# A change to a kernel

A Trainium2 kernel in raw Bass. Each change is traced through the code before it is run; then its result is given, and at the end why.

## The inputs

The reference program's inputs, by name, type and shape:

~~~text
L0_attn_h: float32 [2, 1024, 512]
L0_attn_Wq_c: float32 [512, 128]
L0_attn_Wq_up: float32 [128, 2048]
L0_attn_Wk: float32 [512, 128]
L0_attn_Wv: float32 [512, 128]
L0_attn_W_comp: float32 [8192, 128]
L0_attn_q_norm_w: float32 [128]
L0_attn_k_norm_w: float32 [128]
L0_attn_sink: float32 [16]
L0_attn_Wg: float32 [4, 512, 512]
L0_attn_Wo: float32 [2048, 512]
L0_ffn_wq_gate: int32 [1408, 512]
L0_ffn_s_gate: float32 [1408]
L0_ffn_wq_up: int32 [1408, 512]
L0_ffn_s_up: float32 [1408]
L0_ffn_wq_down: int32 [512, 1408]
L0_ffn_s_down: float32 [512]
L0_c: float32 [2, 512]
L0_wmod: float32 [512, 3072]
~~~

## The kernel

This version passes the check below. Parts that the changes do not touch are left out, as marked.

~~~python
from collections import namedtuple
from contextlib import ExitStack
import concourse.bass as bass
from concourse import mybir
F32 = mybir.dt.float32
F32R = mybir.dt.float32r
U32 = mybir.dt.uint32
I32 = mybir.dt.int32
ALU = mybir.AluOpType
ACT = mybir.ActivationFunctionType
AX = mybir.AxisListType
P = 128
BATCH, SEQ, C = 2, 1024, 512
KC = C // P
TILES = BATCH * SEQ // P
TPB = SEQ // P
CHUNK = 4
CHUNKS = TILES // CHUNK
W = CHUNK * P
H, D, M = 16, 128, 16
HALF = 32
NB = SEQ // M
HG = 4
# ... lines 24 to 30 left out
HB = HID // P
EARLY = 5
AHEAD_WEIGHTS = 2
# ... lines 34 to 42 left out
R = P // 2
K_LOW, K_TAKE, K_INSIDE, K_CMASK = 0, R, 2 * R, 2 * R + 2 * P
SLIDE = NB - NB // TPB
K_PERSIST = K_CMASK + HG * (NB + SLIDE)
# ... lines 47 to 51 left out
def token_rows(x, tile, half):
    first = tile * P + half * R
    rows = x[bass.ds(first, R), :] if not isinstance(tile, int) else x[first:first + R, :]
    return rows.rearrange("(n m) c -> m n c", m=M)
def half_rows(half):
    return slice(half * R, (half + 1) * R)
def build_program(nc, x_in, W_qkv, Wq_up, W_comp, q_w, k_w, sink, W_go,
                  wq_blocks, s_blocks, s_down, cond, wmod, table, out):
    with ExitStack() as whole:
        def sb(scope, name, shape, dt=F32):
            return scope.enter_context(nc.sbuf_tensor(name, shape, dt))
        banks = whole.enter_context(nc.psum_tensor("banks", [P, 8, 512], F32))
        bank = [banks[:, i] for i in range(8)]
        x_mid = nc.dram_tensor("x_mid", [TILES * P, C], F32, kind="Internal").ap()
        dram = lambda name, shape: nc.dram_tensor(name, shape, F32, kind="Internal").ap()
        q_parts = dram("q_parts", [TILES, P, 2, P])
        k_parts = dram("k_parts", [P, 2, BATCH * (TPB + 1) * P])
        v_parts = dram("v_parts", [BATCH * (TPB + 1) * P, 2, P]), dram("v_steps", [TILES * P, 2, P])
# ... lines 70 to 72 left out
        x_tok = x_in.rearrange("b t c -> (b t) c")
        out_tok = out.rearrange("b t c -> (b t) c")
        identity = sb(whole, "identity", [P, P])
        ident = identity[:]
        arena = sb(whole, "arena", [P, 2 * EARLY * C])
# ... lines 78 to 83 left out
        row = sb(whole, "row", [P, BATCH, C])
# ... lines 85 to 88 left out
        for name in ("stat", "var", "rs", "z_done", "tr_mm"):
            norm[name] = whole.enter_context(nc.semaphore("g_" + name))
# ... lines 91 to 96 left out
            norm["hT"] = (sb(after, "hT_even", [P, 2, KC, W], F32R), late_hT)
        w_in = [whole.enter_context(nc.semaphore(f"w_in{h}")) for h in range(AHEAD_WEIGHTS)]
        norm["h_hi"], norm["h_lo"] = (whole.enter_context(nc.semaphore(n)) for n in ("g_h_hi", "g_h_lo"))
        hi_early = whole.enter_context(nc.semaphore("hi_early"))
        mid_out = [whole.enter_context(nc.semaphore(f"mid_out{slot}")) for slot in range(2)]
        with ExitStack() as attn:
            kons = sb(attn, "kons", [P, K_PERSIST])
# ... lines 104 to 106 left out
            with ExitStack() as first:
                own = projection_buffers(sb, first)
            fold = sb(attn, "fold", [P, H, 2, C], F32R)
            wup = sb(attn, "wup", [P, 2, H * D], F32R)
            ga = sb(attn, "ga", [P, BATCH, C])
            with ExitStack() as folding:
                go_raw = sb(folding, "go_raw", [P, 4, 2 * C])
                go = sb(folding, "go", [P, 4, 2, 2 * C], F32R)
                raw_up = sb(folding, "raw_up", [P, H * D])
            with ExitStack() as scope:
                buffers = attention_buffers(sb, scope)
                sem = semaphores(nc, scope)
                front, units = front_programs(
                    sem, banks, bank, own, x_tok, W_qkv, W_comp, W_go, Wq_up, q_w, k_w, sink, cond, wmod, s_down, table, kons,
                    ident, csil, arena, q_parts, k_parts, v_parts, ck_parts, ckq_parts, sinkb, sink_e, fold, ga, wup, modT2,
                    row, norm["z"], go_raw, go, raw_up)
                attention = attention_programs(
                    sem, buffers, units, banks, bank, x_tok, x_mid, q_parts, k_parts, v_parts, ck_parts, ckq_parts, table,
# ... lines 125 to 147 left out
        with ExitStack() as scope:
            sb(scope, "feed_forward", [P, 2 * HB * WB + 2 * 2 * KC * W + W + 4 * W])
            ffn_block(nc, scope, sb, bank, x_mid, out_tok, ident, arena, xs_ffn, xs_in, wq_words, sg, row,
                      modT2, inexact, norm, w_hi, w_lo, w_in, hi_early, mid_out, gus)
Programs = namedtuple("Programs", "sync scalar vector gpsimd tensor")
Units = namedtuple("Units", "load_rest stored late_in rope_in sink_steps up_lo go_lo f_lo sd_done unit high low")
def semaphores(nc, scope, prefix=""):
# ... lines 155 to 159 left out
    def sem(name):
        made.append(nc.alloc_semaphore(prefix + name))
        return made[-1]
    return sem
# ... lines 164 to 170 stand in the diff
UNIT_BANK = (2, 3, 6, 7)
UNIT_FREE = (7, 8, 11, 12)
KV = 2 * D
def projection_buffers(sb, scope):
# ... lines 175 to 185 stand in the diff
        kr=([P, CHUNK], F32), kw_col=([P, 1], F32), qw_col=([P, 1], F32), kqw=([P, 1], F32), kw_row=([P, D], F32),
# ... lines 187 to 226 stand in the diff
        "go_hi", "go_lo", "f_mm", "f_hi", "f_lo", "cols_mm", "gate_mm", "gate_step", "row_step",
        "rows_done", "cols_done"))
    up_hi, up_lo, kqw_done, ckq_hi, ckq_lo = map(sem, ("up_hi", "up_lo", "kqw_done", "ckq_hi", "ckq_lo"))
    keys4 = banks[:, 5:7].rearrange("p b (t n) -> p (b t) n", n=KV)[:, :, 0:D]
    values4 = banks[:, 5:7].rearrange("p b (t n) -> p (b t) n", n=KV)[:, :, D:KV]
# ... lines 232 to 255 stand in the diff
                         W_comp[:, piece * PER_PIECE * KC:(piece + 1) * PER_PIECE * KC]).then_inc(comp_in[piece], 16)
        for b in range(BATCH):
# ... lines 258 to 292 stand in the diff
        repeat_rows(act, csil, silu_rows, rows_done)
        act.dma_start(ident, table[:, K_IDENT:K_IDENT + P]).then_inc(table_in, 16)
        act.dma_start(qw_col[:], q_w.rearrange("(p a) -> p a", a=1)).then_inc(small_in, 16)
        act.dma_start(kw_col[:], k_w.rearrange("(p a) -> p a", a=1)).then_inc(small_in, 16)
# ... lines 297 to 352 stand in the diff
        def fold_high(g):
            act.wait_ge(f_mm, 4 * (g + 1))
            if g == 0:
                act.wait_ge(comp_mm, 1)
            for f in range(HG):
# ... lines 358 to 402 stand in the diff
        act.activation(ck_sq[:], bank[1][:, 0:P], ACT.Square, accum_out=cs1[:, 0:1]).then_inc(ck_act, 1)
        act.wait_ge(ck_pe, 2)
        act.activation(ckT[:], bank[2][:, 0:P], ACT.Copy).then_inc(ck_act, 1)
        act.activation(ckq[:, :, 0], bank[2][:, 0:P].rearrange("p (b n) -> p b n", b=BATCH), ACT.Copy,
                       scale=qw_col[:, 0:1]).then_inc(ckq_hi, 1)
        act.wait_ge(ck_act, 3)
        for b in range(BATCH):
            for half in range(2):
                last = act.activation(ck_dup[:, b, half], ckT[:, b * NB:(b + 1) * NB], ACT.Copy)
        last.then_inc(ck_act, 1)
        go_high(4)
# ... lines 414 to 416 left out
        for n in range(5, STEPS):
            go_high(n)
            if n == 5:
                act.wait_ge(ck_dve, 3)
                act.dma_start(ck_parts.rearrange("b p a n -> p b a n"), ck_pad[:].bitcast(F32)
                              ).then_inc(zero_stored, 16)
                act.wait_ge(ckq_lo, 1)
                act.dma_start(ckq_parts.rearrange("b p a n -> p b a n"), ckq[:].bitcast(F32)).then_inc(zero_stored, 16)
            if n % 4 == 3:
                fold_high(n // 4 - 1)
    def vector(dve):
        dve.memset(zeros[:].bitcast(F32), 0.0).then_inc(zeroed, 1)
# ... lines 429 to 471 stand in the diff
        dve.tensor_tensor(kqw[:], kw_col[:], qw_col[:], ALU.mult).then_inc(kqw_done, 1)
        dve.tensor_scalar(sink_e[:], sinkb[:], SINK_LIMIT, None, ALU.min).then_inc(sink_steps, 1)
        def go_low(n):
            dve.wait_ge(go_hi, n + 1)
            dve.tensor_tensor(go[:, n % 4, 1], go_raw[:, n % 4], go[:, n % 4, 0].bitcast(F32), ALU.subtract).then_inc(go_lo, 1)
        def fold_low(g):
            for f in range(HG):
# ... lines 479 to 504 stand in the diff
        last.then_inc(sd_done, 1)
        dve.wait_ge(ck_pool, 2)
        dve.tensor_scalar(ck_nd[:], bank[1][:, 0:P], cs1[:, 1:2], None, ALU.mult).then_inc(ck_dve, 1)
        dve.wait_ge(ck_dve, 1)
        dve.tensor_tensor(ck_nd[:], ck_nd[:], kw_row[:], ALU.mult).then_inc(ck_dve, 1)
        dve.wait_ge(ckq_hi, 1)
        dve.scalar_tensor_tensor(ckq[:, :, 1], bank[2][:, 0:P].rearrange("p (b n) -> p b n", b=BATCH), qw_col[:, 0:1],
                                 ckq[:, :, 0].bitcast(F32), ALU.mult, ALU.subtract).then_inc(ckq_lo, 1)
        go_low(4)
        dve.wait_ge(ck_act, 5)
        dve.tensor_tensor(ck_pad[:, :, 1], bank[3][:, 0:BATCH * P].rearrange("p (b n) -> p b n", b=BATCH),
                          ck_pad[:, :, 0].bitcast(F32), ALU.subtract).then_inc(ck_dve, 1)
        for n in range(5, STEPS):
            go_low(n)
            if n % 4 == 3:
                fold_low(n // 4 - 1)
    def gpsimd(pool):
        pool.wait_ge(zeroed, 3)
        def inverse_deviation(c):
            pool.wait_ge(var_done, CHUNK * (c + 1))
            if c:
                pool.wait_ge(z_done, CHUNK * c)
            pool.tensor_scalar(rstd[:, :, 0], meanvar[:, :, 1], 1.0, LN_EPS, ALU.mult, ALU.add).then_inc(rstd_done, 1)
# ... lines 528 to 544 stand in the diff
            x = kn[:, c % 2]
            pool.tensor_tensor(ropa[:], x[:, :, 0:2 * HALF], rope[:, :, 0:2 * HALF], ALU.mult).then_inc(k_rope1, 1)
            pool.tensor_tensor(ropb[:, :, 0:HALF], x[:, :, HALF:2 * HALF],
                               rope[:, :, 2 * HALF:3 * HALF], ALU.mult).then_inc(k_rope1, 1)
# ... lines 549 to 562 stand in the diff
        pool.tensor_tensor(cs1[:, 1:2], cs1[:, 1:2], minus_half[:, 0:1], ALU.pow).then_inc(ck_pool, 1)
    def tensor(pe):
        def transpose(c):
            pe.wait_ge(z_done, CHUNK * (c + 1))
            if c:
# ... lines 568 to 575 stand in the diff
            else:
                pe.wait_ge(q_lo, c)
            for k in range(KC):
                pe.wait_ge(h_done, KC * c + k + 1)
                last = pe.matmul(bank[4][:], raw_qc[:, k], hT[:, k, c * CHUNK:(c + 1) * CHUNK].rearrange("p t n -> p (t n)"),
                                 start=(k == 0), stop=(k == KC - 1))
            last.then_inc(qc_mm, 1)
        def key_value(c):
            if c:
                pe.wait_ge(k_scaled, c)
                pe.wait_ge(v_copied, c)
            for t in range(CHUNK):
                for k in range(KC):
                    last = pe.matmul(bank[5 + t // 2][:, (t % 2) * KV:(t % 2 + 1) * KV], hT[:, k, c * CHUNK + t], raw_kv[:, k],
                                     start=(k == 0), stop=(k == KC - 1))
            last.then_inc(kv_mm, 1)
        def key(c):
            pe.wait_ge(k_rope, c + 1)
            if c:
                pe.wait_ge(k_lo, c)
            for t in range(CHUNK):
                last = pe.transpose(bank[7][:, t * P:(t + 1) * P], kn[:, c % 2, t], ident)
            last.then_inc(kT_mm, 1)
        def columns(place, section):
            for q in range(KC):
                n = KC * place + q
                for k in range(KC):
                    last = pe.matmul(bank[1][:, 2 * n:2 * n + 2], section[:, k, q * P:(q + 1) * P], csil[:, k],
                                     start=(k == 0), stop=(k == KC - 1))
            return last
# ... lines 606 to 614 left out
        for n in range(WARM):
            pe.matmul(bank[7][:, 0:2 * P], zeros[:, 0], zeros[:].rearrange("p a n -> p (a n)"), start=True, stop=True)
        pe.wait_ge(csil_done, 1)
        pe.wait_ge(shift_in, 16)
        wide_columns(bank[5], first_two[:, 0])
        pe.wait_ge(scale_in, 16)
        wide_columns(bank[6], first_two[:, 1]).then_inc(mod_mm, 1)
# ... lines 622 to 636 stand in the diff
            pe.wait_ge(comp_in[m // PER_PIECE], 16)
            for k in range(KC):
                last = pe.matmul(bank[0][:, 0:P].rearrange("p (t n) -> p t n", n=PER), comp_raw[:, m, k],
                                 halves[:, k, :, m * PER:(m + 1) * PER], start=(m == 0 and k == 0), stop=(m == M - 1 and k == KC - 1))
            if m == M - 1:
                last.then_inc(comp_mm, 1)
        def fold_step(n):
            g, i = n // 4, n % 4
            pe.wait_ge(go_lo, n + 1)
            if n == 0:
                pe.wait_ge(k_scaled, CHUNKS)
                pe.wait_ge(v_copied, CHUNKS)
                pe.wait_ge(k_lo, CHUNKS)
                pe.wait_ge(gate_out, 2)
            for f in range(HG):
# ... lines 652 to 656 left out
                for u, (a, b) in enumerate(((0, 0), (0, 1), (1, 0))):
                    last = pe.matmul(bank[fold_bank(g) + f][:], go[:, n % 4, a, f * P:(f + 1) * P], go[:, n % 4, b, C:2 * C],
                                     start=(i == 0 and u == 0), stop=(i == 3 and u == 2))
            last.then_inc(f_mm, 1)
        def gate_rows(n, arrived, count):
            pe.wait_ge(arrived, count)
# ... lines 663 to 682 stand in the diff
        pe.transpose(bank[1][:, 0:P], ck_raw[:], ident).then_inc(ck_pe, 1)
        fold_step(1)
        pe.wait_ge(ck_dve, 2)
        pe.transpose(bank[2][:, 0:P], ck_nd[:], ident).then_inc(ck_pe, 1)
        fold_step(2)
        pe.wait_ge(ck_act, 4)
        for b in range(BATCH):
            last = pe.transpose(bank[3][:, b * P:(b + 1) * P], ck_dup[:, b].rearrange("p h n -> p (h n)"), ident)
# ... lines 691 to 702 left out
    def unit_high(act, f):
        act.wait_ge(unit_mm, f + 1)
        act.activation(fold[:, H - HG + f, 0], bank[UNIT_BANK[f]][:], ACT.Copy).then_inc(f_hi, 1)
# ... lines 706 to 717 left out
        last = act.activation(silu_rows[:, :, b * SHARE:(b + 1) * SHARE], csil[:, :, b:b + 1].broadcast_to([P, KC, SHARE]),
                              ACT.Copy)
    last.then_inc(done, 1)
def gate_steps(dve, products, sign, mag, gate, step):
    dve.tensor_scalar(sign, products, 0.0, 2.0, ALU.is_ge, ALU.mult).then_inc(step, 1)
    dve.tensor_scalar(mag, products, -1.0, None, ALU.mult).then_inc(step, 1)
    dve.wait_ge(step, 2)
    dve.tensor_scalar(sign, sign, -1.0, None, ALU.add).then_inc(step, 1)
    dve.scalar_tensor_tensor(mag, products, 0.25, mag, ALU.max, ALU.max).then_inc(step, 1)
    dve.wait_ge(step, 4)
    for b in range(BATCH):
        own = slice(b * SHARE, (b + 1) * SHARE)
        for share in range(BATCH):
            dve.tensor_tensor(gate[share * SHARE:(share + 1) * SHARE, b], sign[own], mag[own], ALU.mult).then_inc(step, 1)
    dve.wait_ge(step, 4 + BATCH * BATCH)
# ... lines 733 to 749 left out
    for part in (over_raw, over_go, over_up, opening):
# ... lines 751 to 753 left out
def attention_programs(sem, buffers, units, banks, bank, x_tok, x_mid, q_parts, k_parts, v_parts, ck_parts, ckq_parts, table, kons,
# ... lines 755 to 758 left out
     v_st, ss, rq, exponent, epsilon, qn, ropb, qT) = (buffers[n] for n in (
         "logits cs prob ws wr cmx csm crs squares_w flag ones pp both aoT y_t x_t pc q_st rope_st k_st v_st "
         "ss rq exponent epsilon qn ropb2 qT").split())
# ... lines 762 to 770 left out
    s = {n: sem("a_" + n) for n in names}
    Q, T, O, Y = bank[4:8]
    T_COMP, T_PROBS = bank[2:4]
    S = banks[:, 0:2].rearrange("p b (u n) -> p (b u) n", n=KEYS)
# ... lines 775 to 827 left out
    def tensor(pe):
# ... lines 829 to 835 left out
        def query(g):
            if opening(g, 0):
                units.unit(pe, 0)
                pe.wait_ge(units.up_lo, 1)
                pe.wait_ge(units.f_lo, 2 * HG + 1)
            if opening(g, 3):
                units.unit(pe, 3)
            wait(pe, f"q_in{g.tile_slot}", g.loaded())
            wait(pe, "q_sc", g.n(1))
            cols = slice(g.j * WG, (g.j + 1) * WG)
            three(Q[:], [((q_st[:, g.tile_slot, 0], q_st[:, g.tile_slot, 1]), (wup[:, 0, cols], wup[:, 1, cols]))]
                  ).then_inc(s["q_mm"], 1)
            for c, f in ((0, 1), (1, 2)):
                if opening(g, c):
                    units.unit(pe, f)
# ... lines 851 to 952 left out
    def scalar(act):
        def out_high(g):
            wait(act, "cv_mm", g.n())
            wait(act, "wp_mm", g.n(2))
            act.activation(by_head(aoT[:, g.slot, 0]), by_unit(O[:]), ACT.Copy).then_inc(s["ao_hi"], 1)
# ... lines 958 to 1030 left out
    def vector(dve):
# ... lines 1032 to 1034 left out
        def compressed_logits(g):
            wait(dve, "sc_mm", g.n())
            wait(dve, "c_sub", g.n(4))
            first = SLIDE if g.starts_batch else NB - g.blocks
# ... lines 1039 to 1139 left out
            dve.tensor_tensor(norm["hT"][0][:, 1, k], full[k % 2], norm["hT"][0][:, 0, k].bitcast(F32), ALU.subtract
                              ).then_inc(norm["h_lo"], 1)
# ... lines 1142 to 1214 left out
            pool.tensor_scalar(norm["rstd"][:], norm["meanvar"][:, :, 1], 1.0, LN_EPS, ALU.mult, ALU.add).then_inc(norm["rs"], 1)
            pool.wait_ge(norm["rs"], 1)
            pool.tensor_tensor(norm["rstd"][:], norm["rstd"][:], norm["minus_half"][:], ALU.pow).then_inc(norm["rs"], 1)
        steps(pool, (3, masked_high), (0, square_sum), (0, rsqrt), (2, compressed_less_max), (5, add_tile),
              (2, over_sum_last), (0, rotate), (2, compressed_over_sum), (0, rotate_rest), after={1: first_deviation})
    def sync(sp):
# ... lines 1221 to 1254 left out
        def load_x(t, slot):
            for half in range(2):
                sp.dma_start(x_t[half_rows(half), slot], token_rows(x_tok, t, half)).then_inc(s[f"x_in{slot}"], 16)
# ... lines 1258 to 1302 left out
def ffn_block(nc, scope, sb, bank, x_mid, out_tok, ident, arena, xs, x_in, wq_words, sg, row, modT, inexact,
              norm, w_hi, w_lo, w_in, hi_early, mid_out, gus):
    sem = semaphores(nc, scope, "g_")
# ... lines 1306 to 1308 left out
    z, stats, meanvar, rstd, minus_half, minus_zero = (norm[n] for n in (
        "z", "stats", "meanvar", "rstd", "minus_half", "minus_zero"))
    stat, var, rs, z_done, tr_mm = (norm[n] for n in ("stat", "var", "rs", "z_done", "tr_mm"))
    hfull, hT = norm["hfull"], norm["hT"]
# ... lines 1313 to 1315 left out
    w_in = w_in + [sem(f"w_in{h}") for h in range(AHEAD_WEIGHTS, HB)]
# ... lines 1317 to 1327 left out
        for slot in range(2):
# ... lines 1329 to 1348 left out
        for slot in range(2):
# ... lines 1350 to 1377 left out
        def transpose(c, k):
            pe.wait_ge(z_done, CHUNK * (c + 1))
            for t in range(CHUNK):
                last = pe.transpose(channel_bank(c, k)[:, t * P:(t + 1) * P], z[:, t, k * P:(k + 1) * P], ident)
            last.then_inc(tr_mm, 1)
# ... lines 1383 to 1417 left out
    def _(act):
        def channels(c, k):
            n, b = KC * c + k, c // (CHUNKS // BATCH)
            act.wait_ge(tr_mm, n + 1)
            if c >= 2:
                act.wait_ge(gu_mm, HB * (c - 1))
            if n:
                act.wait_ge(h_lo, n)
            act.activation(hT[c % 2][:, 0, k], channel_bank(c, k)[:], ACT.Identity, scale=modT[:, KC + k, b:b + 1],
                           bias=modT[:, k, b:b + 1]).then_inc(h_hi, 1)
            act.activation(hfull[:], channel_bank(c, k)[:], ACT.Identity, scale=modT[:, KC + k, b:b + 1],
                           bias=modT[:, k, b:b + 1]).then_inc(h_hi, 1)
# ... lines 1430 to 1433 left out
        for c in range(CHUNKS):
            for h in range(HB):
# ... lines 1436 to 1441 left out
                act.activation(gu[:, n % 2], GU[2 * (n % 2)][:], ACT.Silu,
                               scale=sg[:, 0, h:h + 1]).then_inc(silued, 1)
# ... lines 1444 to 1450 left out
    def _(dve):
# ... lines 1452 to 1469 left out
        def normal(c, tiles):
            dve.wait_ge(rs, 2 * (c + 1))
            if c:
                dve.wait_ge(tr_mm, KC * c)
            for t in tiles:
                if c >= 1:
                    dve.wait_ge(y2, CHUNK * (c - 1))
                dve.tensor_scalar(z[:, t], xs[:, c % 2, t], meanvar[:, t, 0:1], rstd[:, t:t + 1],
                                  ALU.subtract, ALU.mult).then_inc(z_done, 1)
# ... lines 1479 to 1612 left out
~~~

## The check

Each version is built for the chip and then run in the instruction-level simulator with its race detector on. The run must end, and the outputs must be finite and agree with the reference within bounds. A version can fail by a data race, a semaphore race, a deadlock, NaN or inf, wrong values, a read of memory that it has not written, or a refusal by the build. The simulator fills memory that was never written with NaN and refuses most reads of bytes that still belong to an earlier tile.

## Change 1, to the kernel above

~~~diff
--- before.py
+++ after.py
@@ -164,7 +164,6 @@
 WARM = 32
 PIECES_COMP = 4
 PER_PIECE = M // PIECES_COMP
-LAST_KEY = 4
 SHARE = P // BATCH
 STEPS = 16
 GATE_BANK = (4, 3)
@@ -175,11 +174,13 @@
     under_fold = dict(hT=([P, KC, TILES, P], F32), comp_raw=([P, M, KC, D], F32))
     under_wup = dict(raw_qkv=([P, KC, P + KV], F32), ksq=([P, CHUNK, D], F32), kn=([P, 2, CHUNK, D], F32),
                      rope_all=([P, TPB * P], F32))
-    under_ga = dict(q_out=([P, CHUNK, 2, P], F32R))
-    beside_go = dict(gap=([P, 4 * 2 * C + 2 * 2 * 2 * C], F32), mod_cols=([P, 2, KC, C], F32))
-    under_raw_up = dict(v_out=([P, CHUNK, 2, 2, P], F32R))
+    q_half, v_half, k_half = ([P, CHUNK, 2, P], F32R), ([P, CHUNK, 2, 2, P], F32R), ([P, 2, CHUNK, P], F32R)
+    under_ga = dict(q_even=q_half)
+    under_go_raw = dict(x_late=([P, 2, CHUNK, C], F32))
+    under_go = dict(gap=([P, 2 * 2 * 2 * C], F32), q_odd=q_half, v_odd=v_half, k_odd=k_half)
+    under_raw_up = dict(v_even=v_half)
     beyond = dict(
-        k_out=([P, 2, CHUNK, P], F32R), v32=([P, BATCH * (TPB + 1), P], F32), v_less=([P, CHUNK, P], F32),
+        k_even=k_half, v32=([P, BATCH * (TPB + 1), P], F32), v_less=([P, CHUNK, P], F32),
         zeros=([P, 2, P], F32R), ropa=([P, CHUNK, 2 * HALF], F32), ropb=([P, CHUNK, 2 * HALF], F32), sdrow=([P, C], F32),
         ccol=([P, KC, BATCH], F32), modT=([P, 2 * KC, BATCH], F32), stats=([P, CHUNK, 6], F32),
         meanvar=([P, CHUNK, 2], F32), rstd=([P, CHUNK, 1], F32), minus_half=([P, CHUNK], F32), kss=([P, CHUNK], F32),
@@ -187,40 +188,43 @@
         ck_raw=([P, P], F32), ck_sq=([P, P], F32), ck_nd=([P, D], F32), ck_dup=([P, BATCH, 2, NB], F32), cs1=([P, 2], F32),
         ck_pad=([P, BATCH, 2, P], F32R), ckT=([P, BATCH * NB], F32), ckq=([P, BATCH, 2, NB], F32R))
     made = {}
-    for part in (under_fold, under_wup, under_ga, beside_go, under_raw_up, beyond):
+    for part in (under_fold, under_wup, under_ga, under_go_raw, under_go, under_raw_up, beyond):
         for name, (shape, dt) in part.items():
             made[name] = sb(scope, name, shape, dt)
     return made
 def front_programs(sem, banks, bank, own, x_tok, W_qkv, W_comp, W_go, Wq_up, q_w, k_w, sink, cond, wmod,
                    s_down, table, kons, ident, csil, arena, q_parts, k_parts, v_parts, ck_parts, ckq_parts,
                    sinkb, sink_e, fold, ga, wup, modT2, row, rows4, go_raw, go, raw_up):
-    (hT, comp_raw, raw_qkv, ksq, kn, rope_all, q_out, v_out, k_out, v32, v_less, zeros, ropa, ropb, sdrow,
+    (hT, comp_raw, raw_qkv, ksq, kn, rope_all, x_late, v32, v_less, zeros, ropa, ropb, sdrow,
      ccol, modT, stats, meanvar, rstd, minus_half, kss, kr, kw_col, qw_col, kqw, kw_row, ck_raw, ck_sq, ck_nd, ck_dup,
      cs1, ck_pad, ckT, ckq) = (own[n] for n in (
-         "hT comp_raw raw_qkv ksq kn rope_all q_out v_out k_out v32 v_less zeros ropa ropb sdrow ccol "
+         "hT comp_raw raw_qkv ksq kn rope_all x_late v32 v_less zeros ropa ropb sdrow ccol "
          "modT stats meanvar rstd minus_half kss kr kw_col qw_col kqw kw_row ck_raw ck_sq ck_nd ck_dup cs1 "
          "ck_pad ckT ckq").split())
     first_two = comp_raw[:, M // 2:].rearrange("p m k d -> p (m k d)").rearrange("p (n k c) -> p n k c", n=2, k=KC)
     raw_qc, raw_kv = raw_qkv[:, :, 0:P], raw_qkv[:, :, P:]
     TWO = 2 * KC * C
-    xs = arena[:, 0:TWO].rearrange("p (s t c) -> p s t c", s=2, t=CHUNK)
+    x_soon = arena[:, 0:TWO].rearrange("p (s t c) -> p s t c", s=2, t=CHUNK)
+    xs = x_soon[:, 0], x_soon[:, 1], x_late[:, 0], x_late[:, 1]
     silu_rows = arena[:, TWO:TWO + KC * P].rearrange("p (k n) -> p k n", k=KC)
     mod_two = arena[:, 0:TWO].rearrange("p (n k c) -> p n k c", n=2, k=KC)
-    mod_cols = own["mod_cols"]
+    q_out, v_out, k_out = ((own[name + "_even"], own[name + "_odd"]) for name in "qvk")
     gates, sign, mag = rows4[:, 0:2], rows4[:, 2], rows4[:, 3]
     table_in, rope_in, mod_in, w_in, small_in, late_in = map(sem, (
         "table_in", "rope_in", "mod_in", "w_in", "small_in", "late_in"))
-    x_even, x_odd = sem("x_even"), sem("x_odd")
+    x_in = [sem(f"x_in{c}") for c in range(CHUNKS)]
     comp_in = [sem(f"comp_in{r}") for r in range(PIECES_COMP)]
     ring_in = [sem(f"ring_in{r}") for r in range(4)]
-    shift_in, scale_in, cols_in = map(sem, ("shift_in", "scale_in", "cols_in"))
+    shift_in, scale_in = map(sem, ("shift_in", "scale_in"))
+    cols_in = [sem(f"cols_in{n}") for n in range(2)]
     zeroed, csil_done, mod_mm, mod_done = map(sem, ("zeroed", "csil_done", "mod_mm", "mod_done"))
     sink_steps, stats_done, var_done, rstd_done, z_done, hT_mm, h_done = map(sem, (
         "sink_steps", "stats_done", "var_done", "rstd_done", "z_done", "hT_mm", "h_done"))
     qc_mm, kv_mm, v_copied, k_sq, k_sum, k_rs, k_scaled, k_rope1, k_rope, kT_mm = map(sem, (
         "qc_mm", "kv_mm", "v_copied", "k_sq", "k_sum", "k_rs", "k_scaled", "k_rope1", "k_rope", "kT_mm"))
-    q_hi, q_lo, k_hi, k_lo, v_hi, v_lo, v_diff, v_dhi, v_dlo, q_stored, v_stored, k_stored, zero_stored = map(sem, (
-        "q_hi", "q_lo", "k_hi", "k_lo", "v_hi", "v_lo", "v_diff", "v_dhi", "v_dlo", "q_stored", "v_stored", "k_stored", "zero_stored"))
+    q_hi, q_lo, k_hi, k_lo, v_hi, v_lo, v_diff, v_dhi, v_dlo, zero_stored = map(sem, (
+        "q_hi", "q_lo", "k_hi", "k_lo", "v_hi", "v_lo", "v_diff", "v_dhi", "v_dlo", "zero_stored"))
+    q_stored, v_stored, k_stored = ([sem(f"{name}_stored{slot}") for slot in range(2)] for name in "qvk")
     gate_out, unit_mm, sd_done = map(sem, ("gate_out", "unit_mm", "sd_done"))
     comp_mm, ck_act, ck_pe, ck_dve, ck_pool = map(sem, ("comp_mm", "ck_act", "ck_pe", "ck_dve", "ck_pool"))
     go_hi, go_lo, f_mm, f_hi, f_lo, cols_mm, gate_mm, gate_step, row_step, rows_done, cols_done = map(sem, (
@@ -232,24 +236,19 @@
     def load_go(sp, n):
         if n >= 4:
             sp.wait_ge(go_lo, n - 3)
+        else:
+            sp.wait_ge(hT_mm, KC * (3 + n // 2))
         sp.dma_start(go_raw[:, n % 4], W_go[:, n]).then_inc(ring_in[n % 4], 16)
     def load_rest(sp):
         for n in range(STEPS - HG, STEPS):
             load_go(sp, n)
     def stored(sp):
         sp.wait_ge(zero_stored, 16 * (2 * BATCH + 2))
-        sp.wait_ge(q_stored, 16 * CHUNKS)
-        sp.wait_ge(v_stored, 2 * 16 * CHUNKS)
-        sp.wait_ge(k_stored, 16 * CHUNKS)
+        for slot in range(2):
+            sp.wait_ge(q_stored[slot], 16 * CHUNKS // 2)
+            sp.wait_ge(v_stored[slot], 2 * 16 * CHUNKS // 2)
+            sp.wait_ge(k_stored[slot], 16 * CHUNKS // 2)
     def sync(sp):
-        def load_x(c):
-            slot = c % 2
-            if c >= 2:
-                sp.wait_ge(hT_mm, c - 1)
-            for t in range(CHUNK):
-                for half in range(2 if c else 1):
-                    sp.dma_start(xs[half_rows(half), slot, t], token_rows(x_tok, c * CHUNK + t, half)
-                                 ).then_inc((x_even, x_odd)[slot], 16)
         def load_comp(piece):
             at = slice(piece * PER_PIECE, (piece + 1) * PER_PIECE)
             sp.dma_start(comp_raw[:, at].rearrange("p m k d -> p (m k) d"),
@@ -258,35 +257,36 @@
             sp.dma_start(ccol[:, :, b], cond[b].rearrange("(k p) -> p k", p=P), allow_slow_non_contiguous=True
                          ).then_inc(mod_in, 16)
         sp.dma_start(first_two[:, 0], wmod[:, 0]).then_inc(shift_in, 16)
-        load_x(0)
+        load_x(sp, 0, 0)
         sp.dma_start(first_two[:, 1], wmod[:, 1]).then_inc(scale_in, 16)
         sp.dma_start(raw_qkv[:], W_qkv).then_inc(w_in, 16)
-        load_x(1)
+        for c in range(1, CHUNKS):
+            load_x(sp, c, 0)
         for piece in range(PIECES_COMP // 2):
             load_comp(piece)
-        load_x(2)
         sp.wait_ge(mod_mm, 1)
         for piece in range(PIECES_COMP // 2, PIECES_COMP):
             load_comp(piece)
-        load_x(3)
+        sp.wait_ge(hT_mm, KC * 2)
+        sp.dma_start(mod_two[:, 0], wmod[:, 2]).then_inc(w_in, 16)
+        sp.dma_start(mod_two[:, 1], wmod[:, 5]).then_inc(mod_in, 16)
         for n in range(4):
             load_go(sp, n)
-        for n in range(2):
-            sp.dma_start(mod_cols[:, n], wmod[:, 3 + n]).then_inc(cols_in, 16)
-        sp.wait_ge(hT_mm, CHUNKS - 1)
-        sp.dma_start(mod_two[:, 0], wmod[:, 2]).then_inc(w_in, 16)
-        sp.wait_ge(hT_mm, CHUNKS)
-        sp.dma_start(mod_two[:, 1], wmod[:, 5]).then_inc(mod_in, 16)
         sp.dma_start(sdrow[:], s_down.partition_broadcast(P)).then_inc(small_in, 16)
         for n in range(4, 6):
             load_go(sp, n)
-        sp.wait_ge(v_stored, 2 * 16 * CHUNKS)
+        sp.wait_ge(v_stored[0], 2 * 16 * CHUNKS // 2)
         sp.dma_start(raw_up[:], Wq_up).then_inc(late_in, 16)
+        for n in range(2):
+            sp.wait_ge(gate_mm, n + 1)
+            sp.dma_start(mod_two[:, n], wmod[:, 3 + n]).then_inc(cols_in[n], 16)
         for n in range(6, STEPS - HG):
             load_go(sp, n)
+    def load_x(queue, c, half):
+        for t in range(CHUNK):
+            queue.dma_start(xs[c][half_rows(half), t], token_rows(x_tok, c * CHUNK + t, half)).then_inc(x_in[c], 16)
     def scalar(act):
-        for t in range(CHUNK):
-            act.dma_start(xs[half_rows(1), 0, t], token_rows(x_tok, t, 1)).then_inc(x_even, 16)
+        load_x(act, 0, 1)
         act.wait_ge(mod_in, 16 * BATCH)
         act.activation(csil[:], ccol[:], ACT.Silu).then_inc(csil_done, 1)
         act.wait_ge(csil_done, 1)
@@ -297,56 +297,63 @@
         act.dma_start(kw_row[:], k_w.partition_broadcast(P)).then_inc(small_in, 16)
         for h in range(2):
             act.dma_start(sinkb[half_rows(h)], sink[h].partition_broadcast(R)).then_inc(small_in, 16)
+        for c in range(1, CHUNKS):
+            load_x(act, c, 1)
         act.wait_ge(mod_mm, 1)
         act.activation(modT[:, 0:KC], wide_column(bank[5]), ACT.Copy).then_inc(mod_done, 1)
         act.activation(modT[:, KC:2 * KC], wide_column(bank[6]), ACT.Identity, bias=1.0).then_inc(mod_done, 1)
         act.wait_ge(mod_done, 2)
         def channels(c, b):
-            act.wait_ge(hT_mm, c + 1)
             for k in range(KC):
+                act.wait_ge(hT_mm, KC * c + k + 1)
                 act.activation(hT[:, k, c * CHUNK:(c + 1) * CHUNK].rearrange("p t n -> p (t n)"), bank[k][:], ACT.Identity,
                                scale=modT[:, KC + k, b:b + 1], bias=modT[:, k, b:b + 1]).then_inc(h_done, 1)
-        def query_key_value(c, b):
+        def query(c):
+            slot = c % 2
             act.wait_ge(qc_mm, c + 1)
-            if c:
-                act.wait_ge(q_stored, 16 * c)
-            act.activation(q_out[:, :, 0], bank[4][:].rearrange("p (t n) -> p t n", t=CHUNK), ACT.Copy).then_inc(q_hi, 1)
+            if c >= 2:
+                act.wait_ge(q_stored[slot], 16 * (c // 2))
+            act.activation(q_out[slot][:, :, 0], bank[4][:].rearrange("p (t n) -> p t n", t=CHUNK), ACT.Copy).then_inc(q_hi, 1)
+            act.wait_ge(q_lo, c + 1)
+            act.dma_start(q_parts[c * CHUNK:(c + 1) * CHUNK].rearrange("t p a n -> p t a n"), q_out[slot][:].bitcast(F32)
+                          ).then_inc(q_stored[slot], 16)
+        def key_value(c, b):
             act.wait_ge(kv_mm, c + 1)
             if c:
                 act.wait_ge(k_sum, c)
             act.activation(ksq[:], keys4, ACT.Square).then_inc(k_sq, 1)
             act.activation(v32[:, c * CHUNK + b + 1:(c + 1) * CHUNK + b + 1], values4, ACT.Copy).then_inc(v_copied, 1)
-            store_query(c)
+        def value_parts(c, b):
+            slot = c % 2
             act.wait_ge(v_copied, c + 1)
-            if c:
-                act.wait_ge(v_stored, 2 * 16 * c)
-            act.activation(v_out[:, :, 0, 0], v32[:, c * CHUNK + b + 1:(c + 1) * CHUNK + b + 1], ACT.Copy).then_inc(v_hi, 1)
+            if c >= 2:
+                act.wait_ge(v_stored[slot], 2 * 16 * (c // 2))
+            act.activation(v_out[slot][:, :, 0, 0], v32[:, c * CHUNK + b + 1:(c + 1) * CHUNK + b + 1], ACT.Copy).then_inc(v_hi, 1)
             act.wait_ge(v_diff, c + 1)
-            act.activation(v_out[:, :, 1, 0], v_less[:], ACT.Copy).then_inc(v_dhi, 1)
-        def store_query(c):
-            act.wait_ge(q_lo, c + 1)
-            act.dma_start(q_parts[c * CHUNK:(c + 1) * CHUNK].rearrange("t p a n -> p t a n"), q_out[:].bitcast(F32)
-                          ).then_inc(q_stored, 16)
+            act.activation(v_out[slot][:, :, 1, 0], v_less[:], ACT.Copy).then_inc(v_dhi, 1)
         def store_value(c):
             act.wait_ge(v_dlo, c + 1)
             act.wait_ge(v_lo, c + 1)
             for kind, first in enumerate((c * CHUNK + c // (CHUNKS // BATCH) + 1, c * CHUNK)):
                 act.dma_start(v_parts[kind][first * P:(first + CHUNK) * P].rearrange("(t p) b n -> p t (b n)", p=P),
-                              v_out[:, :, kind].rearrange("p t b n -> p t (b n)").bitcast(F32)).then_inc(v_stored, 16)
+                              v_out[c % 2][:, :, kind].rearrange("p t b n -> p t (b n)").bitcast(F32)).then_inc(v_stored[c % 2], 16)
+        def key(c):
+            slot = c % 2
+            act.wait_ge(kT_mm, c + 1)
+            if c >= 2:
+                act.wait_ge(k_stored[slot], 16 * (c // 2))
+            act.activation(k_out[slot][:, 0], bank[7][:].rearrange("p (t n) -> p t n", t=CHUNK),
+                           ACT.Copy, scale=kqw[:, 0:1]).then_inc(k_hi, 1)
         def store_key(c, b):
             act.wait_ge(k_lo, c + 1)
             act.dma_start(k_parts[:, :, (c * CHUNK + b + 1) * P:((c + 1) * CHUNK + b + 1) * P],
-                          k_out[:].rearrange("p a t n -> p a (t n)").bitcast(F32)).then_inc(k_stored, 16)
-        def key(c):
-            act.wait_ge(kT_mm, c + 1)
-            if c:
-                act.wait_ge(k_stored, 16 * c)
-            act.activation(k_out[:, 0], bank[7][:].rearrange("p (t n) -> p t n", t=CHUNK),
-                           ACT.Copy, scale=kqw[:, 0:1]).then_inc(k_hi, 1)
+                          k_out[c % 2][:].rearrange("p a t n -> p a (t n)").bitcast(F32)).then_inc(k_stored[c % 2], 16)
         def go_high(n):
             act.wait_ge(ring_in[n % 4], 16 * (n // 4) + 16)
             if n == 2:
-                act.wait_ge(cols_mm, 2)
+                act.wait_ge(q_stored[1], 16 * CHUNKS // 2)
+                act.wait_ge(v_stored[1], 2 * 16 * CHUNKS // 2)
+                act.wait_ge(k_stored[1], 16 * CHUNKS // 2)
             if n >= 4:
                 act.wait_ge(f_mm, n - 3)
             act.activation(go[:, n % 4, 0], go_raw[:, n % 4], ACT.Copy).then_inc(go_hi, 1)
@@ -358,45 +365,48 @@
                 act.activation(fold[:, g * HG + f, 0], bank[fold_bank(g) + f][:], ACT.Copy).then_inc(f_hi, 1)
         act.wait_ge(kqw_done, 1)
         act.wait_ge(zeroed, 2)
-        for i in range(CHUNKS + 1):
-            if i < CHUNKS:
-                channels(i, i // (CHUNKS // BATCH))
-            if i == 0:
+        batch = lambda c: c // (CHUNKS // BATCH)
+        for c in range(CHUNKS):
+            channels(c, batch(c))
+            if c == 0:
                 act.dma_start(rope_all[:], table[:, K_ROPE:K_ROPE + TPB * P]).then_inc(rope_in, 16)
-                act.dma_start(kons[:], table[:, 0:K_PERSIST]).then_inc(rope_in, 16)
-                for b in range(BATCH):
-                    first = b * (TPB + 1) * P
-                    act.dma_start(k_parts[:, :, first:first + P], zeros[:].bitcast(F32)).then_inc(zero_stored, 16)
-                    act.dma_start(v_parts[0][first:first + P], zeros[:].bitcast(F32)).then_inc(zero_stored, 16)
                 act.wait_ge(sink_steps, 1)
                 act.activation(sink_e[:], sink_e[:], ACT.Exp).then_inc(sink_steps, 1)
-            if i >= 1:
-                query_key_value(i - 1, (i - 1) // (CHUNKS // BATCH))
-            if i >= 2:
-                key(i - 2)
-            if i >= 1:
-                store_value(i - 1)
-            if i >= 2:
-                store_key(i - 2, (i - 2) // (CHUNKS // BATCH))
-            if i == CHUNKS - 1:
-                go_high(0)
-                go_high(1)
+            if c >= 1:
+                value_parts(c - 1, batch(c - 1))
+                store_value(c - 1)
+            if c >= 2:
+                key(c - 2)
+                store_key(c - 2, batch(c - 2))
+            query(c)
+            key_value(c, batch(c))
+        go_high(0)
+        value_parts(CHUNKS - 1, BATCH - 1)
+        store_value(CHUNKS - 1)
+        key(CHUNKS - 2)
+        store_key(CHUNKS - 2, BATCH - 1)
+        act.dma_start(kons[:], table[:, 0:K_PERSIST]).then_inc(rope_in, 16)
+        for b in range(BATCH):
+            first = b * (TPB + 1) * P
+            act.dma_start(k_parts[:, :, first:first + P], zeros[:].bitcast(F32)).then_inc(zero_stored, 16)
+            act.dma_start(v_parts[0][first:first + P], zeros[:].bitcast(F32)).then_inc(zero_stored, 16)
         def gate_row(n):
             act.wait_ge(gate_mm, n + 1)
             act.activation(gates[:, n], bank[GATE_BANK[n]][:], ACT.Copy).then_inc(gate_out, 1)
+        go_high(1)
+        gate_row(0)
+        key(CHUNKS - 1)
+        store_key(CHUNKS - 1, BATCH - 1)
+        gate_row(1)
+        act.wait_ge(late_in, 16)
+        act.activation(wup[:, 0], raw_up[:], ACT.Copy).then_inc(up_hi, 1)
+        go_high(2)
+        go_high(3)
         act.wait_ge(cols_mm, 2)
         act.activation(modT2[:, 0:KC], bank[1][:, 0:2 * KC].rearrange("p (k b) -> p k b", b=BATCH), ACT.Copy
                        ).then_inc(cols_done, 1)
         act.activation(modT2[:, KC:2 * KC], bank[1][:, 2 * KC:4 * KC].rearrange("p (k b) -> p k b", b=BATCH),
                        ACT.Identity, bias=1.0).then_inc(cols_done, 1)
-        go_high(2)
-        go_high(3)
-        gate_row(0)
-        key(CHUNKS - 1)
-        store_key(CHUNKS - 1, BATCH - 1)
-        act.wait_ge(late_in, 16)
-        act.activation(wup[:, 0], raw_up[:], ACT.Copy).then_inc(up_hi, 1)
-        gate_row(1)
         act.wait_ge(comp_mm, 1)
         act.activation(ck_raw[:], bank[0][:, 0:P], ACT.Copy).then_inc(ck_act, 1)
         act.wait_ge(ck_pe, 1)
@@ -429,43 +439,43 @@
         dve.memset(v32[:, 0:BATCH * (TPB + 1):TPB + 1], 0.0).then_inc(zeroed, 1)
         dve.memset(minus_half[:], -0.5).then_inc(zeroed, 1)
         def normal(c):
-            slot = c % 2
-            dve.wait_ge((x_even, x_odd)[slot], 2 * 16 * CHUNK * (c // 2 + 1))
+            dve.wait_ge(x_in[c], 2 * 16 * CHUNK)
             if c:
                 dve.wait_ge(rstd_done, 2 * c)
             for t in range(CHUNK):
-                dve.bn_stats(stats[:, t], xs[:, slot, t]).then_inc(stats_done, 1)
+                dve.bn_stats(stats[:, t], xs[c][:, t]).then_inc(stats_done, 1)
             for t in range(CHUNK):
                 dve.wait_ge(stats_done, CHUNK * c + t + 1)
                 dve.bn_aggr(meanvar[:, t], stats[:, t]).then_inc(var_done, 1)
             dve.wait_ge(var_done, CHUNK * (c + 1))
             dve.wait_ge(rstd_done, 2 * (c + 1))
             for t in range(CHUNK):
-                dve.tensor_scalar(xs[:, slot, t], xs[:, slot, t], meanvar[:, t, 0:1], rstd[:, t, 0:1],
+                dve.tensor_scalar(xs[c][:, t], xs[c][:, t], meanvar[:, t, 0:1], rstd[:, t, 0:1],
                                   ALU.subtract, ALU.mult).then_inc(z_done, 1)
-        def query_key_value(c, b):
+        def query_key(c):
             dve.wait_ge(q_hi, c + 1)
-            dve.tensor_tensor(q_out[:, :, 1], bank[4][:].rearrange("p (t n) -> p t n", t=CHUNK),
-                              q_out[:, :, 0].bitcast(F32), ALU.subtract).then_inc(q_lo, 1)
+            dve.tensor_tensor(q_out[c % 2][:, :, 1], bank[4][:].rearrange("p (t n) -> p t n", t=CHUNK),
+                              q_out[c % 2][:, :, 0].bitcast(F32), ALU.subtract).then_inc(q_lo, 1)
             dve.wait_ge(k_sq, c + 1)
             if c:
                 dve.wait_ge(k_rs, 2 * c)
             dve.tensor_reduce(kss[:], ksq[:], AX.X, ALU.add).then_inc(k_sum, 1)
-            dve.wait_ge(v_hi, c + 1)
-            dve.tensor_tensor(v_out[:, :, 0, 1], v32[:, c * CHUNK + b + 1:(c + 1) * CHUNK + b + 1],
-                              v_out[:, :, 0, 0].bitcast(F32), ALU.subtract).then_inc(v_lo, 1)
             dve.wait_ge(k_rs, 2 * (c + 1))
             if c >= 2:
                 dve.wait_ge(kT_mm, c - 1)
             dve.tensor_tensor(kn[:, c % 2], keys4, kr[:].unsqueeze(2).broadcast_to([P, CHUNK, D]),
                               ALU.mult).then_inc(k_scaled, 1)
+        def value(c, b):
+            dve.wait_ge(v_hi, c + 1)
+            dve.tensor_tensor(v_out[c % 2][:, :, 0, 1], v32[:, c * CHUNK + b + 1:(c + 1) * CHUNK + b + 1],
+                              v_out[c % 2][:, :, 0, 0].bitcast(F32), ALU.subtract).then_inc(v_lo, 1)
             dve.wait_ge(v_dhi, c + 1)
-            dve.tensor_tensor(v_out[:, :, 1, 1], v_less[:], v_out[:, :, 1, 0].bitcast(F32),
+            dve.tensor_tensor(v_out[c % 2][:, :, 1, 1], v_less[:], v_out[c % 2][:, :, 1, 0].bitcast(F32),
                               ALU.subtract).then_inc(v_dlo, 1)
         def key(c):
             dve.wait_ge(k_hi, c + 1)
-            dve.scalar_tensor_tensor(k_out[:, 1], bank[7][:].rearrange("p (t n) -> p t n", t=CHUNK), kqw[:, 0:1],
-                                     k_out[:, 0].bitcast(F32), ALU.mult, ALU.subtract).then_inc(k_lo, 1)
+            dve.scalar_tensor_tensor(k_out[c % 2][:, 1], bank[7][:].rearrange("p (t n) -> p t n", t=CHUNK), kqw[:, 0:1],
+                                     k_out[c % 2][:, 0].bitcast(F32), ALU.mult, ALU.subtract).then_inc(k_lo, 1)
         dve.wait_ge(zeroed, 3)
         normal(0)
         dve.wait_ge(small_in, 16 * 5)
@@ -479,26 +489,31 @@
                 dve.wait_ge(f_hi, HG * g + f + 1)
                 dve.tensor_tensor(fold[:, g * HG + f, 1], bank[fold_bank(g) + f][:], fold[:, g * HG + f, 0].bitcast(F32),
                                   ALU.subtract).then_inc(f_lo, 1)
-        for i in range(CHUNKS + 1):
-            if i + 1 < CHUNKS:
-                normal(i + 1)
-            if i >= 1:
-                query_key_value(i - 1, (i - 1) // (CHUNKS // BATCH))
-            if i >= 2:
-                key(i - 2)
-            if i == CHUNKS - 1:
-                go_low(0)
-                go_low(1)
+        normal(1)
+        normal(2)
+        query_key(0)
+        normal(3)
+        value(0, 0)
+        for c in range(1, CHUNKS):
+            if c >= 2:
+                key(c - 2)
+            query_key(c)
+            if c < CHUNKS - 1:
+                value(c, c // (CHUNKS // BATCH))
+        go_low(0)
+        value(CHUNKS - 1, BATCH - 1)
+        key(CHUNKS - 2)
+        go_low(1)
+        dve.wait_ge(gate_out, 1)
+        dve.wait_ge(q_stored[0], 16 * CHUNKS // 2)
+        gate_steps(dve, gates[:, 0], sign, mag, ga, gate_step)
+        key(CHUNKS - 1)
+        dve.wait_ge(gate_out, 2)
+        gate_steps(dve, gates[:, 1], sign, mag, row, row_step)
+        dve.wait_ge(up_hi, 1)
+        dve.tensor_tensor(wup[:, 1], raw_up[:], wup[:, 0].bitcast(F32), ALU.subtract).then_inc(up_lo, 1)
         go_low(2)
         go_low(3)
-        dve.wait_ge(gate_out, 1)
-        dve.wait_ge(q_stored, 16 * CHUNKS)
-        gate_steps(dve, gates[:, 0], sign, mag, ga, gate_step)
-        key(CHUNKS - 1)
-        dve.wait_ge(up_hi, 1)
-        dve.tensor_tensor(wup[:, 1], raw_up[:], wup[:, 0].bitcast(F32), ALU.subtract).then_inc(up_lo, 1)
-        dve.wait_ge(gate_out, 2)
-        gate_steps(dve, gates[:, 1], sign, mag, row, row_step)
         dve.wait_ge(small_in, 16 * 6)
         for b in range(BATCH):
             last = dve.tensor_tensor(row[:, b], row[:, b], sdrow[:], ALU.mult)
@@ -528,17 +543,17 @@
             pool.wait_ge(rstd_done, 2 * c + 1)
             pool.tensor_tensor(rstd[:, :, 0], rstd[:, :, 0], minus_half[:], ALU.pow).then_inc(rstd_done, 1)
         def key_value(c, b):
-            pool.wait_ge(v_copied, c + 1)
-            if c:
-                pool.wait_ge(v_dlo, c)
-            pool.tensor_tensor(v_less[:], v32[:, c * CHUNK + b + 1:(c + 1) * CHUNK + b + 1],
-                               v32[:, c * CHUNK + b:(c + 1) * CHUNK + b], ALU.subtract).then_inc(v_diff, 1)
             pool.wait_ge(k_sum, c + 1)
             if c:
                 pool.wait_ge(k_scaled, c)
             pool.tensor_scalar(kr[:], kss[:], 1.0 / D, RMS_EPS, ALU.mult, ALU.add).then_inc(k_rs, 1)
             pool.wait_ge(k_rs, 2 * c + 1)
             pool.tensor_tensor(kr[:], kr[:], minus_half[:], ALU.pow).then_inc(k_rs, 1)
+            pool.wait_ge(v_copied, c + 1)
+            if c:
+                pool.wait_ge(v_dlo, c)
+            pool.tensor_tensor(v_less[:], v32[:, c * CHUNK + b + 1:(c + 1) * CHUNK + b + 1],
+                               v32[:, c * CHUNK + b:(c + 1) * CHUNK + b], ALU.subtract).then_inc(v_diff, 1)
             pool.wait_ge(k_scaled, c + 1)
             tile0 = (c % (TPB // CHUNK)) * CHUNK
             rope = rope_all[:, tile0 * P:(tile0 + CHUNK) * P].rearrange("p (t n) -> p t n", n=P)
@@ -549,14 +564,13 @@
             pool.tensor_tensor(ropb[:, :, HALF:], x[:, :, 0:HALF], rope[:, :, 3 * HALF:], ALU.mult).then_inc(k_rope1, 1)
             pool.wait_ge(k_rope1, 3 * c + 3)
             pool.tensor_tensor(x[:, :, 0:2 * HALF], ropa[:], ropb[:], ALU.add).then_inc(k_rope, 1)
-        inverse_deviation(0)
-        for i in range(CHUNKS + 1):
-            if i + 1 < CHUNKS:
-                inverse_deviation(i + 1)
-            if i == 1:
-                pool.wait_ge(rope_in, 32)
-            if i >= 1:
-                key_value(i - 1, (i - 1) // (CHUNKS // BATCH))
+        for c in range(CHUNKS - 1):
+            inverse_deviation(c)
+        pool.wait_ge(rope_in, 16)
+        for c in range(CHUNKS):
+            key_value(c, c // (CHUNKS // BATCH))
+            if c == 0:
+                inverse_deviation(CHUNKS - 1)
         pool.wait_ge(ck_act, 2)
         pool.tensor_scalar(cs1[:, 1:2], cs1[:, 0:1], 1.0 / D, RMS_EPS, ALU.mult, ALU.add).then_inc(ck_pool, 1)
         pool.wait_ge(ck_pool, 1)
@@ -568,8 +582,8 @@
                 pe.wait_ge(h_done, KC * c)
             for k in range(KC):
                 for t in range(CHUNK):
-                    last = pe.transpose(bank[k][:, t * P:(t + 1) * P], xs[:, c % 2, t, k * P:(k + 1) * P], ident)
-            last.then_inc(hT_mm, 1)
+                    last = pe.transpose(bank[k][:, t * P:(t + 1) * P], xs[c][:, t, k * P:(k + 1) * P], ident)
+                last.then_inc(hT_mm, 1)
         def query(c):
             if c == 0:
                 pe.wait_ge(w_in, 16)
@@ -622,15 +636,13 @@
         pe.wait_ge(table_in, 16)
         transpose(0)
         query(0)
-        transpose(1)
         pe.wait_ge(mod_done, 2)
         key_value(0)
-        for i in range(2, CHUNKS + 1):
-            if i < CHUNKS:
-                transpose(i)
-            query(i - 1)
-            key_value(i - 1)
-            key(i - 2)
+        for c in range(1, CHUNKS):
+            transpose(c)
+            query(c)
+            key_value(c)
+            key(c - 1)
         PER = R // M
         halves = hT[:].rearrange("p k t (h n) -> p k (t h) n", h=2)
         def comp(m):
@@ -663,20 +675,20 @@
             for k in range(KC):
                 last = pe.matmul(bank[GATE_BANK[n]][:], silu_rows[:, k], mod_two[:, n, k], start=(k == 0), stop=(k == KC - 1))
             last.then_inc(gate_mm, 1)
-        pe.wait_ge(h_done, KC * CHUNKS)
-        pe.wait_ge(cols_in, 2 * 16)
-        for n in range(2):
-            columns(n, mod_cols[:, n]).then_inc(cols_mm, 1)
         pe.wait_ge(rows_done, 1)
         for m in range(M):
             comp(m)
-            if m == LAST_KEY - 1:
+            if m == 3:
                 pe.wait_ge(q_lo, CHUNKS)
                 gate_rows(0, w_in, 32)
-            elif m == LAST_KEY:
+            elif m == 7:
+                gate_rows(1, mod_in, 16 * BATCH + 16)
                 key(CHUNKS - 1)
-            elif m == M - 5:
-                gate_rows(1, mod_in, 16 * BATCH + 16)
+            elif m == 11:
+                pe.wait_ge(cols_in[0], 16)
+                columns(0, mod_two[:, 0]).then_inc(cols_mm, 1)
+        pe.wait_ge(cols_in[1], 16)
+        columns(1, mod_two[:, 1]).then_inc(cols_mm, 1)
         fold_step(0)
         pe.wait_ge(ck_act, 1)
         pe.wait_ge(cols_done, 2)
~~~

### Trace

1. Hunks in order.
- `LAST_KEY` goes.
- `projection_buffers`: q/v/k output buffers split into even and odd; `x_late`, `gap`, and no `mod_cols`.
- `xs` becomes four chunk views. `x_in` has four semaphores, `cols_in` two, and `q/v/k_stored` two each.
- `load_go` waits on `hT_mm` for n<4; `stored` waits per slot.
- Sync: x loads issued early, `mod_two` loaded at `hT_mm` 8, then reloaded with `wmod` 3 and 4 after `gate_mm`.
- Scalar: loads half 1 of x and splits query/key/value; kons and zero DMAs move later, gate rows earlier.
- Vector and gpsimd are reordered.
- PE: `hT_mm` increments per k, keys come one chunk after, and the columns move to m=11 and after the comp loop.

2. Do the overlays line up byte for byte?
- fold: 65536 against hT 32768 + comp_raw 32768.
- wup: 16384 against 6144+2048+4096+4096.
- ga: 4096 against q_even 4096.
- go_raw: 16384 against x_late 2·4·512·4=16384.
- go: 32768 against gap 16384 + q_odd 4096 + v_odd 8192 + k_odd 4096.
- raw_up: 8192 against v_even 8192.
The old middle part was 32768+16384=49152 and the new one is the same, so the space does not grow.

3. go_raw over x_late. Slots 0,1 cover chunk 2 and slots 2,3 cover chunk 3. `load_go(0)` waits `hT_mm` 4·3=12, the last transpose of chunk 2; n=2 waits 16, the end of chunk 3. The transposes follow `z_done`, so the vector reads and writes in place are behind them too. n=4 waits `go_lo` 1, so ring slot 0 has been read by both engines.

4. x arrival. Each chunk gets 4 tiles × 2 halves × 16 = 128, and `normal` waits `2 * 16 * CHUNK` = 128. Each semaphore serves one chunk, so only the full total meets the wait. The two queues write partitions 0–63 and 64–127. Chunks 0,1 take arena floats 0–4095; `silu_rows` starts at 4096 and ends at 4608, inside 5120.

5. go over the odd buffers. Slots 0,1 lie in gap, so `go_high(0)` and `go_high(1)` touch nothing live. Slot 2 covers q_odd and the first half of v_odd; slot 3 covers the rest and k_odd. `go_high` at n==2 waits `q_stored[1]` 32, `v_stored[1]` 64, `k_stored[1]` 32. Chunks 1 and 3 give 2·16, 2·2·16 and 2·16. The low halves on vector wait `go_hi` 3 and 4, which come after those waits.

6. ga over q_even: vector waits `q_stored[0]` 32, chunks 0 and 2. raw_up over v_even: sync waits `v_stored[0]` 64. Slot reuse, c=2: `v_stored[0]` 32 can only come from the two DMAs of chunk 0, since chunk 2's are issued later by the same scalar program. c=3 is the same with slot 1.

7. wup over raw_qkv, ksq, kn and rope_all. Before `wup[:, 0]`, scalar waited `k_lo` 4 in `store_key(3)`. Vector issues that after its `k_sum` 4 read of ksq, and PE's projection reads are behind `kv_mm` 4. Vector writes `wup[:, 1]` after `k_hi` 4, which follows `kT_mm` 4, which follows `k_rope` 4. All readers are behind it.

8. Removed wait: `pe.wait_ge(h_done, KC * CHUNKS)`. Does comp, writing bank 0 and reading all of hT, lose its guard? `query(3)` waits `h_done` 4·3+3+1=16 on PE first. That also frees banks 0–3 for columns (1) and gate 1 (3). Gate 0 writes bank 4 after `q_lo` 4.

9. mod_two. First load at `hT_mm` 8: both arena chunks are transposed. `w_in` 16 in `query(0)` cannot be met by this second load, since `hT_mm` 8 comes after `query(0)` on PE. `mod_in` 32 is likewise passed before `channels(0)`, on which transpose(1) depends. Reload n waits `gate_mm` n+1, attached to the last matmul reading that half; `cols_in[n]` orders each columns call. Both `cols_mm` come before scalar's read of bank 1, and `cols_done` 2 before PE reuses it.

10. rope_in is shared by rope_all and kons. Pool waits 16. The kons DMA is issued after `store_key(2)` waited `k_lo` 3, which needs pool past `key_value(2)`. Thus only rope_all can meet the wait of 16.

11. Deadlock, first trips. PE: transpose(0), query(0), key_value(0). Vector: normal 0,1,2; pool gives deviations 0..2. Vector `query_key(0)`: `q_hi` 1, `k_sq` 1, then `k_rs` 2, which pool gives before its `v_copied` wait. Pool then needs `k_scaled` 1, which vector gives before `normal(3)`, then runs `inverse_deviation(3)`: `z_done` 12 from normal(2), and `var_done` 16 from normal(3). normal(3) completes. `value(0)` needs `v_hi` 1 from scalar at c=1 after `channels(1)`, which needs only PE transpose(1). `v_diff` 1 comes from `key_value(0)` on pool.

12. Middle trip, c=2. PE passed key(0) on `k_rope` 1. Scalar: channels(2), value_parts(1), `store_value(1)` waits `v_dlo` 2, given by vector `value(1)`; key(0), then `k_lo` 1 from vector `key(0)`, then query(2). Vector's order is value(1), key(0), query_key(2), the same order. PE key(1) needs `k_rope` 2 and `k_lo` 1, both given.

13. Last trips. c=3: scalar value_parts(2), key(1), query(3), key_value(3); vector value(2), key(1), query_key(3). PE key(2) needs `k_rope` 3 and `k_lo` 2. After it: scalar go_high(0), value 3, key 2, go_high(1), gate 0, key 3, gate 1; vector go_low(0), value 3, key 2, go_low(1), gate 0, key 3, gate 1. PE gives gate 0 at m=3, gate 1 then key 3 at m=7. Scalar's key(3) stands before gate_row(1), while PE makes both without needing either. Sync needs `go_lo` 1 and 2, `v_stored[0]`, and `gate_mm` 1 and 2, all before m=11. late_in then frees wup. go_high(2),(3) need rings already loaded, and `cols_mm` 2 needs nothing from scalar after key(3). `fold_step(0)` waits `k_lo` 4 and `gate_out` 2, both earlier. No cycle.

14. Reused scratch. `v_less`: pool waits `v_dlo` c. `kr`: pool waits `k_scaled` c. `kn[c%2]`: `kT_mm` c-1. `rstd`: `z_done` 4c. The per-k `hT_mm` lets scalar read bank k while PE writes bank k+1, different banks; PE returns only on `h_done` 4c.

15. What is not printed: who first writes the arena after the fold now that columns read it later, the full list of semaphores (six more), and any use of `LAST_KEY` elsewhere. No printed line makes these fail.

16. Weighing: every overlay and every new wait has matching counts, and the hand schedule runs to the end. The riskiest new access is `go[:, 2..3]` over q_odd, v_odd and k_odd, closed by the three `*_stored[1]` waits in `go_high` at n==2. The forecast is a pass, with a small remainder for the unseen arena users.

Verdict before the run: it passes the check (chance of passing: 84 in 100).

### Result

The version failed with a data race.

~~~text
PsumBankConflict: PSUM bank conflict (core 0): DVE READ(banks) and the earlier Activation READ(banks) both use PSUM bank 5, partitions 0-31, and nothing orders them: the earlier instruction is Activation instruction #37 and engine DVE is only synchronized with Activation instructions through #36.
Prior Instruction I-482 : ACT Activation out=[dt.float32@v32_set+128:[[2304, 128], [1, 512]]] in=[dt.float32@banks_set+2688:[[4096, 128], [256, 4], [1, 128]], 0, 1, 0] func=ActivationFunctionType.Copy  update:S[v_copied]++1
Current Instruction I-1352 : DVE TensorTensor wait:S[k_rs]>=2 out=[dt.float32@kn_set:[[1024, 128], [1, 512]]] in=[dt.float32@banks_set+2560:[[4096, 128], [256, 4], [1, 128]], dt.float32@kr_set:[[4, 128], [1, 4], [0, 128]]] op=AluOpType.mult  update:S[k_scaled]++1
~~~

## Trying a fix

The message pairs the Activation copy of `values4` into `v32` (offset 2688, `v_copied`) with the vector multiply reading `keys4` (offset 2560, `S[k_rs]>=2`), chunk 0. Both views lie in banks 5 and 6, and different columns of one bank still conflict. Scalar squares the keys (`k_sq` 1), then copies the values. Vector needs only `k_sq` 1 for `k_sum`, pool answers with `k_rs` 2, and the multiply may meet the copy. Before the change vector waited `v_hi` c+1 before the multiply, and pool waited `v_copied` c+1 before `k_rs`. The change moved both behind it. The repair can order the multiply after the copy. A vector wait on `v_copied` c+1 does this directly and keeps pool's new order. The other printed readers of banks 4 and 7 follow `q_hi` and `k_hi`.

~~~diff
--- before.py
+++ after.py
@@ -464,4 +464,5 @@
             if c >= 2:
                 dve.wait_ge(kT_mm, c - 1)
+            dve.wait_ge(v_copied, c + 1)
             dve.tensor_tensor(kn[:, c % 2], keys4, kr[:].unsqueeze(2).broadcast_to([P, CHUNK, D]),
                               ALU.mult).then_inc(k_scaled, 1)
~~~

The wait puts each multiply behind that chunk's copy. It closes no cycle: scalar's `key_value(c)` needs only `kv_mm` c+1 and `k_sum` c before `v_copied`, never `k_scaled` c+1. All `v_copied` increments come from scalar in order, so the count is sound, and no space is added. What remains is a second fault that the early stop hid, most likely among the left-out users of the arena or the fold banks. Chance of passing: 82 in 100.

The patched version passed the check.

The pass confirms that the missing order behind the copy was the only fault the check found in this version. The wait cures it; the patched version was not run on a chip. It gives up only an overlap of multiply and copy within a chunk, which the bank rule forbids, and keeps pool's new order. Pool's `v_copied` wait put back ahead of `k_rs` would also order them, but that was not run.

## Why change 1 failed

The rule is from the message and the Trainium skill's PSUM page: two engines may not use one bank and quadrant at once, two reads included. `v_hi`, which scalar raised only after waiting for the copy, and pool's early wait each protected the read before. By that page an overlap on a chip raises `PSUM_COLLISION` and mostly gives colliding readers wrong data; whether these two would overlap in time was not run.

The trace in hindsight. Step 11 went by the fault. It noted that vector needs "`k_rs` 2, which pool gives before its `v_copied` wait", and used this only to show progress, without asking what the old order had protected. Step 14 listed `v_less`, `kr`, `kn` and `rstd` but left out banks 5 and 6, and considered bank sharing only for banks 0–3. Step 16 then took matching counts as enough.

The diff showed both moved waits: vector's `v_hi` wait went behind the multiply, and pool's `v_copied` wait went behind its `k_rs` increments. Following `k_rs` back reaches `k_sq` and stops short of the copy.

Step 1 is also loose: "keys come one chunk after" is no change, since the old loop ran `key(i - 2)` after `key_value(i - 1)`, the same lag.

To carry over. When a change moves or drops a wait that ordered a PSUM access, directly or through a third engine, trace the waits that remain back to the last access of that bank and quadrant by the other engine. Count reads of disjoint columns as accesses too.
